# Row-normalised graph aggregation with residual and layer normalisation

A Trainium2 kernel in raw Bass, and a series of changes to it. Each change is traced through the code, then its result is given.

The kernel walks 32 row tiles of `adj`, each held as four quarters of 32 rows, with two alternating slots for most per-tile buffers. The scalar engine counts positive entries with a Sign activation and scales rows by the root of the count, the vector engine adds the mask and transposes 32×32 blocks into `incT`, and the tensor engine multiplies them with `x` into `edge[s]`. From tile 2 on, 26 of the 32 blocks are split into a rounded high part and a low remainder in `inc_split`, made by the scalar and gpsimd engines, while 6 blocks stay in fp32. The vector engine then divides by the degree, adds the residual and normalises each row, and the sync engine stores it. Every hand-over between engines is a counted semaphore wait written in the code.

## The reference

~~~python
import numpy as np
import jax
import jax.numpy as jnp
def _softmax(x, axis=-1):
    return jax.nn.softmax(x, axis=axis)
def _gelu(x):
    return jax.nn.gelu(x, approximate=True)
def _silu(x):
    return jax.nn.silu(x)
def _sigmoid(x):
    return jax.nn.sigmoid(x)
def _layernorm(x, axis=-1, eps=1e-05):
    m = jnp.mean(x, axis=axis, keepdims=True)
    v = jnp.var(x, axis=axis, keepdims=True)
    return (x - m) / jnp.sqrt(v + eps)
def _scatter_add(tgt, idx, src, axis=0):
    return tgt.at[idx].add(src)
def _segment_sum(src, seg, n):
    return jax.ops.segment_sum(src, seg, n)
kernel_name = 'mk_adj_resnorm_d1_adj_r2_c579a3'
def setup_inputs(seed: int=0):
    np.random.seed(seed)
    _w = jnp.asarray
    def _rec_inputs():
        import jax
        import jax.numpy as jnp
        _gk = jax.random.key(seed)
        x = -0.0002928 + 1 * jax.random.normal(jax.random.fold_in(_gk, 1), (4096, 256), jnp.float32)
        _a = jax.random.bernoulli(jax.random.fold_in(_gk, 2), 0.00195312, (4096, 4096))
        _a = jnp.logical_or(_a, jnp.swapaxes(_a, -1, -2))
        _a = jnp.logical_or(_a, jnp.eye(4096, dtype=bool))
        _af = _a.astype(jnp.float32)
        _af = _af * jax.random.uniform(jax.random.fold_in(_gk, 3), (4096, 4096), jnp.float32, 0.05, 5.41998)
        adj = _af
        return (x, adj)
    x, adj = _rec_inputs()
    def _L0_gnn_setup():
        import jax, jax.numpy as jnp
        import numpy as np
        N = 4096
        D = 256
        EPS = 1e-12
        key = jax.random.key(seed)
        k1, k2 = jax.random.split(key)
        cur = jax.random.normal(k1, (N, D), dtype=jnp.float32)
        incidence_m = jax.random.normal(k2, (N, N), dtype=jnp.float32)
        return {'cur': cur, 'incidence_m': incidence_m}
    _L0_gnn_all = _L0_gnn_setup()
    _L0_gnn_in = {k: v for k, v in _L0_gnn_all.items() if k in ()}
    del _L0_gnn_all
    return {'x': x, 'adj': adj}
def reference(x, adj):
    import jax
    import jax.numpy as jnp
    def _L0_gnn_ref(cur, incidence_m):
        import jax, jax.numpy as jnp
        import numpy as np
        N = 4096
        D = 256
        EPS = 1e-12
        mask = incidence_m > 0
        head = jax.lax.stop_gradient(mask.astype(incidence_m.dtype))
        head = head / jnp.maximum(jnp.sqrt(jnp.sum(head * head, axis=-1, keepdims=True)), EPS)
        inc = incidence_m + head
        edge_fea = inc @ cur
        edge_degree = jnp.sum(inc, axis=-1, keepdims=True)
        return edge_fea / edge_degree
    x = _layernorm(x + _L0_gnn_ref(x, adj), axis=-1)
    return x
_drawn_inputs = setup_inputs
def setup_inputs(seed=0):
    import zlib
    import numpy as np
    out = dict(_drawn_inputs(seed))
    spreads = {}
    factors = {}
    for name, (base, spread) in spreads.items():
        noise = np.random.default_rng([zlib.crc32(name.encode()), seed]).standard_normal(out[name].shape)
        drawn = base * np.exp(spread * noise) if base else spread * noise
        out[name] = jnp.asarray(drawn.astype(out[name].dtype))
    for name, factor in factors.items():
        out[name] = (out[name] * factor).astype(out[name].dtype)
    return out
~~~

## The kernel

This version passes the check below.

~~~python
import concourse.bass as bass
from concourse import mybir
from contextlib import ExitStack
def gnn_resnorm_kernel(nc: bass.Bass, x: bass.AP, adj: bass.AP, out: bass.AP):
    fp32 = mybir.dt.float32
    fp32r = mybir.dt.float32r
    bf16 = mybir.dt.bfloat16
    ALU = mybir.AluOpType
    ACT = mybir.ActivationFunctionType
    P = 128
    N, D = x.shape
    TILES = N // P
    SQ = 32
    G = P // SQ
    COLS = N // G
    B = COLS // SQ
    NATIVE = 6
    SPLIT = B - NATIVE
    EPS = 1e-5
    SIGN_SCALE = 2.0 ** 60
    SIGN_BIAS = -2.0 ** -90
    FOUR_DMAS = 16 * G
    PORT_ORDER = [0, 2, 1, 3]
    adj_v = adj.rearrange("(t q r) (g c) -> t g r q c", q=G, r=SQ, g=G)
    x_v = x.rearrange("(g b j) d -> g j b d", g=G, j=SQ)
    x_rows = x.rearrange("(t p) d -> t p d", p=P)
    out_rows = out.rearrange("(t p) d -> t p d", p=P)
    ctx = ExitStack()
    with ctx:
        def sb(name, shape, dt):
            return ctx.enter_context(nc.sbuf_tensor(name, shape, dt))
        def pb(name, shape, dt):
            return ctx.enter_context(nc.psum_tensor(name, shape, dt))
        def sem(name):
            return ctx.enter_context(nc.semaphore(name))
        raw = sb("raw", [P, 2, G, COLS], fp32)
        inc = sb("inc", [P, G, COLS], fp32)
        incT = sb("incT", [P, 2, B, G, SQ], fp32)
        x_split = sb("x_split", [P, SPLIT, 2, D], fp32r)
        x_native = sb("x_native", [P, NATIVE, D], fp32)
        inc_split0 = sb("inc_split0", [P, 2, SPLIT, G, SQ], fp32r)
        with nc.sbuf_tensor("x_stage", [P, SPLIT, D], fp32) as x_stage:
            pass
        inc_split1 = sb("inc_split1", [P, 2, SPLIT, G, SQ], fp32r)
        inc_split = [inc_split0, inc_split1]
        rows = sb("rows", [P, 7, D], fp32)
        xres = rows[:, 0:2, :]
        y_main = rows[:, 2, :]
        y = rows[:, 3:5, :]
        result = rows[:, 5:7, :]
        sign_out = sb("sign_out", [P, COLS], bf16)
        part_sums = sb("part_sums", [P, 2, 2, G], fp32)
        count = sb("count", [P, 2, G], fp32)
        norm = sb("norm", [P, 2, G], fp32)
        half = sb("half", [P, G], fp32)
        minus_half = sb("minus_half", [P, 1], fp32)
        sign_bias = sb("sign_bias", [P, 1], fp32)
        table_load = sb("table_load", [P, 1], fp32)
        quad_sum = sb("quad_sum", [P, P], fp32)
        own_quarter = sb("own_quarter", [P, G], fp32)
        deg_pick = sb("deg_pick", [P, G], fp32)
        deg = sb("deg", [P, 1], fp32)
        rdeg = sb("rdeg", [P, 1], fp32)
        stats = sb("stats", [P, 6], fp32)
        stats_seen = sb("stats_seen", [P, 1], fp32)
        mean_var = sb("mean_var", [P, 2, 2], fp32)
        var_eps = sb("var_eps", [P, 2], fp32)
        rstd = sb("rstd", [P, 2], fp32)
        scaled = [pb(f"scaled{i}", [P, COLS], fp32) for i in range(2)]
        edge = [pb(f"edge{i}", [P, 512], fp32) for i in range(2)]
        sums = [pb(f"sums{i}", [P, 512], fp32) for i in range(2)]
        first_sums = [sums[0], sums[1], edge[0], edge[1]]
        raw_in = [[sem(f"raw_in{s}{k}") for k in range(G)] for s in range(2)]
        x_in = [sem(f"x_in{i}") for i in range(4)]
        x_native_in = sem("x_native_in")
        x_hi_by_act = sem("x_hi_by_act")
        x_lo_by_pool = sem("x_lo_by_pool")
        x_lo_by_dve = sem("x_lo_by_dve")
        xres_in = [sem(f"xres_in{s}") for s in range(2)]
        consts_ready = sem("consts_ready")
        const_step = sem("const_step")
        signs_ready = sem("signs_ready")
        first_summed = sem("first_summed")
        first_count = sem("first_count")
        first_norm = sem("first_norm")
        summed = sem("summed")
        count_ready = sem("count_ready")
        norm_ready = sem("norm_ready")
        scaled_ready = sem("scaled_ready")
        inc_ready = sem("inc_ready")
        incT_ready = sem("incT_ready")
        hi_by_act = sem("hi_by_act")
        hi_by_pool = sem("hi_by_pool")
        lo_by_pool = sem("lo_by_pool")
        native_done = sem("native_done")
        edge_ready = sem("edge_ready")
        dve_step = sem("dve_step")
        y_ready = sem("y_ready")
        var_ready = sem("var_ready")
        rstd_ready = sem("rstd_ready")
        result_ready = sem("result_ready")
        stored = [sem(f"stored{s}") for s in range(2)]
        block = ctx.enter_context(nc.Block())
        PAIRS = TILES // 2
        FIRST_SPLIT = 2
        X_AT = [0, 7, 14, 20, SPLIT]
        X_LO_POOL = [0, 1]
        X_LO_DVE = [2, 3]
        ACT_HI = [0, 3]
        POOL_HI = [1, 2]
        def x_part(c, h):
            return x_split[:, X_AT[c]:X_AT[c + 1], h, :]
        def x_staged(c):
            return x_stage[:, X_AT[c]:X_AT[c + 1], :]
        def hi_of(s, q):
            return inc_split[s][:, 0, :, q, :]
        def lo_of(s, q):
            return inc_split[s][:, 1, :, q, :]
        def steps_to(t):
            return 5 * t - FIRST_SPLIT if t >= FIRST_SPLIT else 4 * t
        def load_piece(eng, t, s, k, g):
            eng.dma_start(raw[SQ * g:SQ * (g + 1), s, k, :], adj_v[t, g, :, k, :]).then_inc(raw_in[s][k], 16)
        @block.sync
        def _(sp):
            def load_quarter(t, s, k, reuse):
                if reuse:
                    sp.wait_ge(inc_ready, G * t - 2 * G + k + 1)
                for g in PORT_ORDER:
                    load_piece(sp, t, s, k, g)
            def load_residual(t, s, reuse):
                if reuse:
                    sp.wait_ge(y_ready, t - 1)
                sp.dma_start(xres[:, s, :], x_rows[t]).then_inc(xres_in[s], 16)
            def store(t, s):
                sp.wait_ge(result_ready, t + 1)
                sp.dma_start(out_rows[t], result[:, s, :]).then_inc(stored[s], 16)
            for k in range(G):
                for g in (0, 1):
                    load_piece(sp, 0, 0, k, g)
            for g in PORT_ORDER:
                sp.dma_start(x_native[SQ * g:SQ * (g + 1), :, :], x_v[g, :, SPLIT:B, :]).then_inc(x_native_in, 16)
            for k in range(G):
                load_quarter(1, 1, k, False)
            for c in range(4):
                for g in PORT_ORDER:
                    sp.dma_start(x_stage[SQ * g:SQ * (g + 1), X_AT[c]:X_AT[c + 1], :],
                                 x_v[g, :, X_AT[c]:X_AT[c + 1], :]).then_inc(x_in[c], 16)
            for s in range(2):
                load_residual(s, s, False)
            for s in range(2):
                for k in range(G):
                    load_quarter(2 + s, s, k, True)
            with sp.Fori(2, PAIRS) as u:
                for s in range(2):
                    t = 2 * u + s
                    for k in range(G):
                        load_quarter(t, s, k, True)
                    store(t - 4, s)
                    load_residual(t - 2, s, True)
            for s in range(2):
                store(TILES - 4 + s, s)
                load_residual(TILES - 2 + s, s, True)
            for s in range(2):
                store(TILES - 2 + s, s)
            for s in range(2):
                sp.wait_ge(stored[s], 16 * PAIRS)
        @block.scalar
        def _(act):
            def sign_quarter(t, s, u, q, first=False, reuse=True):
                act.wait_ge(raw_in[s][q], (u + 1) * FOUR_DMAS)
                if not first:
                    act.wait_ge(signs_ready, G * t + q)
                if q == 0 and reuse:
                    act.wait_ge(summed, t - 2)
                nc.scalar.activation(sign_out[:, :], raw[:, s, q, :], ACT.Sign, scale=SIGN_SCALE,
                                     bias=sign_bias[:, 0:1], accum_out=part_sums[:, s, 1, q:q + 1]).then_inc(signs_ready, 1)
            def scale_quarter(t, s, q, first=False):
                if first:
                    act.wait_ge(first_norm, q + 1)
                elif q == 0:
                    act.wait_ge(norm_ready, t)
                if not first or q >= 2:
                    act.wait_ge(inc_ready, G * t + q - 1)
                nc.scalar.mul(scaled[q % 2][:, :], raw[:, s, q, :], norm[:, s, q:q + 1]).then_inc(scaled_ready, 1)
            def round_quarter(t, s, q, reuse=True, staged=False):
                if reuse:
                    act.wait_ge(edge_ready, t - 1)
                if staged:
                    act.wait_ge(x_lo_by_pool, len(X_LO_POOL))
                    act.wait_ge(x_lo_by_dve, len(X_LO_DVE))
                act.wait_ge(incT_ready, G * t + q + 1)
                nc.scalar.copy(hi_of(s, q), incT[:, s, 0:SPLIT, q, :]).then_inc(hi_by_act, 1)
            def split_x_hi(c):
                act.wait_ge(x_in[c], FOUR_DMAS)
                nc.scalar.copy(x_part(c, 0), x_staged(c)).then_inc(x_hi_by_act, 1)
            def tile(t, s, u, signs1=True, signs2=True, reuse=True, staged=False):
                scale_quarter(t, s, 2)
                if signs1:
                    sign_quarter(t + 1, 1 - s, u + s, 2)
                    sign_quarter(t + 1, 1 - s, u + s, 3)
                round_quarter(t, s, 0, reuse, staged)
                scale_quarter(t, s, 3)
                if signs2:
                    sign_quarter(t + 2, s, u + 1, 0)
                if signs1:
                    scale_quarter(t + 1, 1 - s, 0)
                if signs2:
                    sign_quarter(t + 2, s, u + 1, 1)
                if signs1:
                    scale_quarter(t + 1, 1 - s, 1)
                round_quarter(t, s, 3, reuse, staged)
            for k in range(G):
                for g in (2, 3):
                    load_piece(act, 0, 0, k, g)
            act.wait_ge(consts_ready, 1)
            nc.scalar.activation(table_load[:, :], sign_bias[:, :], ACT.Sign)
            sign_quarter(0, 0, 0, 0, first=True, reuse=False)
            sign_quarter(0, 0, 0, 1, reuse=False)
            scale_quarter(0, 0, 0, first=True)
            sign_quarter(0, 0, 0, 2, reuse=False)
            scale_quarter(0, 0, 1, first=True)
            sign_quarter(0, 0, 0, 3, reuse=False)
            scale_quarter(0, 0, 2, first=True)
            scale_quarter(0, 0, 3, first=True)
            for q in range(G):
                sign_quarter(1, 1, 0, q, reuse=False)
            for q in range(G):
                scale_quarter(1, 1, q)
            for c in range(4):
                split_x_hi(c)
            for q in range(G):
                sign_quarter(2, 0, 1, q, reuse=False)
            scale_quarter(2, 0, 0)
            scale_quarter(2, 0, 1)
            sign_quarter(3, 1, 1, 0)
            sign_quarter(3, 1, 1, 1)
            tile(2, 0, 1, reuse=False)
            tile(3, 1, 1, staged=True)
            with act.Fori(2, PAIRS - 1) as u:
                tile(2 * u, 0, u)
                tile(2 * u + 1, 1, u)
            tile(TILES - 2, 0, PAIRS - 1, signs2=False)
            tile(TILES - 1, 1, PAIRS - 1, signs1=False, signs2=False)
        @block.gpsimd
        def _(pool):
            nc.gpsimd.memset(quad_sum[:, :], 0.0).then_inc(const_step, 1)
            nc.gpsimd.memset(half[:, :], 0.5)
            nc.gpsimd.memset(minus_half[:, :], -0.5)
            nc.gpsimd.memset(sign_bias[:, :], SIGN_BIAS)
            nc.gpsimd.memset(own_quarter[:, :], 0.0).then_inc(const_step, 1)
            pool.wait_ge(const_step, 2)
            for g in range(G):
                v = quad_sum[:, :].rearrange("p (g j) -> p g j", g=G)
                nc.gpsimd.affine_select(out=v, in_=v, compare_op=ALU.not_equal, fill=0.5, base=-SQ * g,
                                        pattern=[[0, G], [-1, SQ]], channel_multiplier=1).then_inc(const_step, 1)
                pool.wait_ge(const_step, 3 + g)
            for g in range(G):
                last = nc.gpsimd.memset(own_quarter[SQ * g:SQ * (g + 1), g:g + 1], 2.0)
            last.then_inc(consts_ready, 1)
            def norm_of(t, s):
                pool.wait_ge(count_ready, t)
                nc.gpsimd.tensor_tensor(norm[:, s, :], count[:, s, :], half[:, :], ALU.pow).then_inc(norm_ready, 1)
            def rstd_of(t, s):
                pool.wait_ge(var_ready, t + 1)
                nc.gpsimd.tensor_tensor(rstd[:, s:s + 1], var_eps[:, s:s + 1], minus_half[:, :],
                                        ALU.pow).then_inc(rstd_ready, 1)
            def low_quarter(t, s, q, reuse=False, behind=None):
                if reuse:
                    pool.wait_ge(edge_ready, t - 1)
                if behind is not None:
                    pool.wait_ge(incT_ready, G * t + behind + 1)
                t_split = t - FIRST_SPLIT
                if q in ACT_HI:
                    pool.wait_ge(hi_by_act, len(ACT_HI) * t_split + ACT_HI.index(q) + 1)
                else:
                    pool.wait_ge(hi_by_pool, len(POOL_HI) * t_split + POOL_HI.index(q) + 1)
                nc.gpsimd.tensor_tensor(lo_of(s, q), incT[:, s, 0:SPLIT, q, :], hi_of(s, q).bitcast(fp32),
                                        ALU.subtract).then_inc(lo_by_pool, 1)
            def round_quarter(t, s, q):
                nc.gpsimd.tensor_scalar(hi_of(s, q), incT[:, s, 0:SPLIT, q, :], 1.0, 1.0,
                                        ALU.mult, ALU.mult).then_inc(hi_by_pool, 1)
            def split_x_lo(c):
                pool.wait_ge(x_hi_by_act, c + 1)
                nc.gpsimd.tensor_tensor(x_part(c, 1), x_staged(c), x_part(c, 0).bitcast(fp32),
                                        ALU.subtract).then_inc(x_lo_by_pool, 1)
            def tile(t, s, reuse=True, staged=False, more=True):
                if more:
                    norm_of(t + 1, 1 - s)
                if staged:
                    pool.wait_ge(x_hi_by_act, len(X_AT) - 1)
                    pool.wait_ge(x_lo_by_dve, len(X_LO_DVE))
                low_quarter(t, s, 0, reuse, behind=1)
                round_quarter(t, s, 1)
                rstd_of(t - 2, s)
                low_quarter(t, s, 1, behind=2)
                round_quarter(t, s, 2)
                low_quarter(t, s, 2)
                low_quarter(t, s, 3)
            for q in range(G):
                pool.wait_ge(first_count, q + 1)
                nc.gpsimd.tensor_tensor(norm[:, 0, q:q + 1], count[:, 0, q:q + 1], half[:, 0:1],
                                        ALU.pow).then_inc(first_norm, 1)
            norm_of(1, 1)
            for c in X_LO_POOL:
                split_x_lo(c)
            norm_of(2, 0)
            tile(2, 0, reuse=False)
            tile(3, 1, staged=True)
            with pool.Fori(2, PAIRS - 1) as u:
                tile(2 * u, 0)
                tile(2 * u + 1, 1)
            tile(TILES - 2, 0)
            tile(TILES - 1, 1, more=False)
            for s in range(2):
                rstd_of(TILES - 2 + s, s)
        @block.vector
        def _(dve):
            def split_x_lo(c):
                dve.wait_ge(x_hi_by_act, c + 1)
                nc.vector.tensor_tensor(x_part(c, 1), x_staged(c), x_part(c, 0).bitcast(fp32),
                                        ALU.subtract).then_inc(x_lo_by_dve, 1)
            def first_count_of(q):
                dve.wait_ge(first_summed, q + 1)
                nc.vector.tensor_scalar(count[:, 0, q:q + 1], first_sums[q][:, 0:1], float(N // 2), 1.0,
                                        ALU.add, ALU.max).then_inc(first_count, 1)
            def count_of(t, s):
                dve.wait_ge(summed, t)
                nc.vector.tensor_scalar(count[:, s, :], sums[s][:, G:2 * G], float(N // 2), 1.0,
                                        ALU.add, ALU.max).then_inc(count_ready, 1)
            def inc_quarter(t, s, q, reuse=True, reuse_deg=True):
                if reuse:
                    dve.wait_ge(incT_ready, G * t - G + q + 1)
                if reuse_deg and q == 0:
                    dve.wait_ge(summed, t)
                dve.wait_ge(scaled_ready, G * t + q + 1)
                nc.vector.scalar_tensor_tensor(inc[:, q, :], raw[:, s, q, :], 0.0, scaled[q % 2][:, :],
                                               ALU.is_gt, ALU.add,
                                               accum_out=part_sums[:, s, 0, q:q + 1]).then_inc(inc_ready, 1)
            def transpose_quarter(t, s, q, slot_split=True, reuse_slot=True):
                if q == 0:
                    if slot_split:
                        dve.wait_ge(lo_by_pool, G * (t - FIRST_SPLIT) - G)
                    elif reuse_slot:
                        dve.wait_ge(edge_ready, t - 1)
                    if slot_split:
                        dve.wait_ge(native_done, t - 1 - FIRST_SPLIT)
                dve.wait_ge(inc_ready, G * t + q + 1)
                nc.vector.transpose(incT[:, s, :, q, :],
                                    inc[:, q, :].rearrange("p (b j) -> p b j", j=SQ)).then_inc(incT_ready, 1)
            def residual(t, s, u, native=False):
                def step(ins):
                    ins.then_inc(dve_step, 1)
                def after(k):
                    dve.wait_ge(dve_step, steps_to(t) + k - (1 if native and k > 2 else 0))
                dve.wait_ge(summed, t + 2)
                step(nc.vector.scalar_tensor_tensor(deg_pick[:, :], sums[s][:, 0:G], 1.0, own_quarter[:, :],
                                                    ALU.mult, ALU.mult, accum_out=deg[:, :]))
                yield
                after(1)
                step(nc.vector.reciprocal(rdeg[:, :], deg[:, :]))
                yield
                dve.wait_ge(edge_ready, t + 1)
                dve.wait_ge(xres_in[s], 16 * (u + 1))
                after(2)
                if native:
                    nc.vector.scalar_tensor_tensor(y[:, s, :], edge[s][:, 0:D], rdeg[:, :], xres[:, s, :],
                                                   ALU.mult, ALU.add).then_inc(y_ready, 1)
                else:
                    step(nc.vector.scalar_tensor_tensor(y_main[:, :], edge[s][:, D:2 * D], rdeg[:, :], xres[:, s, :],
                                                        ALU.mult, ALU.add))
                    yield
                    after(3)
                    nc.vector.scalar_tensor_tensor(y[:, s, :], edge[s][:, 0:D], rdeg[:, :], y_main[:, :],
                                                   ALU.mult, ALU.add).then_inc(y_ready, 1)
                yield
                dve.wait_ge(y_ready, t + 1)
                step(nc.vector.bn_stats(stats[:, :], y[:, s, :]))
                yield
                after(4)
                nc.vector.tensor_copy(stats_seen[:, :], stats[:, 0:1])
                step(nc.vector.bn_aggr(mean_var[:, s, :], stats[:, :]))
                yield
                after(5)
                nc.vector.tensor_scalar(var_eps[:, s:s + 1], mean_var[:, s, 1:2], EPS, None,
                                        ALU.add).then_inc(var_ready, 1)
                yield
            def normalise(t, s, u, reuse):
                dve.wait_ge(rstd_ready, t + 1)
                if reuse:
                    dve.wait_ge(stored[s], 16 * u)
                nc.vector.tensor_scalar(result[:, s, :], y[:, s, :], mean_var[:, s, 0:1], rstd[:, s:s + 1],
                                        ALU.subtract, ALU.mult).then_inc(result_ready, 1)
            def tile(t, s, u, native=False, slot_split=True, norm_before=True, reuse_result=True, more=True):
                steps = residual(t - 2, s, u - 1, native)
                inc_quarter(t, s, 0)
                next(steps, None)
                if norm_before:
                    normalise(t - 3, 1 - s, u - 2 + s, reuse_result)
                inc_quarter(t, s, 1)
                next(steps, None)
                transpose_quarter(t, s, 0, slot_split)
                next(steps, None)
                inc_quarter(t, s, 2)
                next(steps, None)
                if more:
                    count_of(t + 1, 1 - s)
                transpose_quarter(t, s, 1, slot_split)
                next(steps, None)
                inc_quarter(t, s, 3)
                next(steps, None)
                transpose_quarter(t, s, 2, slot_split)
                next(steps, None)
                transpose_quarter(t, s, 3, slot_split)
            first_count_of(0)
            first_count_of(1)
            inc_quarter(0, 0, 0, False, False)
            first_count_of(2)
            transpose_quarter(0, 0, 0, False, False)
            inc_quarter(0, 0, 1, False, False)
            first_count_of(3)
            transpose_quarter(0, 0, 1, False, False)
            inc_quarter(0, 0, 2, False, False)
            transpose_quarter(0, 0, 2, False, False)
            inc_quarter(0, 0, 3, False, False)
            transpose_quarter(0, 0, 3, False, False)
            count_of(1, 1)
            for q in range(G):
                inc_quarter(1, 1, q, True, False)
                transpose_quarter(1, 1, q, False, False)
            for c in X_LO_DVE:
                split_x_lo(c)
            count_of(2, 0)
            tile(2, 0, 1, native=True, slot_split=False, norm_before=False)
            tile(3, 1, 1, native=True, slot_split=False, reuse_result=False)
            tile(4, 0, 2, reuse_result=False)
            tile(5, 1, 2)
            with dve.Fori(3, PAIRS - 1) as u:
                tile(2 * u, 0, u)
                tile(2 * u + 1, 1, u)
            tile(TILES - 2, 0, PAIRS - 1)
            tile(TILES - 1, 1, PAIRS - 1, more=False)
            normalise(TILES - 3, 1, PAIRS - 2, True)
            for s in range(2):
                for _ in residual(TILES - 2 + s, s, PAIRS - 1):
                    pass
                normalise(TILES - 2 + s, s, PAIRS - 1, True)
        @block.tensor
        def _(pe):
            def sum_first(q):
                pe.wait_ge(signs_ready, q + 1)
                nc.tensor.matmul(first_sums[q][:, 0:1], quad_sum[:, :], part_sums[:, 0, 1, q:q + 1],
                                 start=True, stop=True).then_inc(first_summed, 1)
            def sum_signs(t, s):
                pe.wait_ge(signs_ready, G * t + G)
                nc.tensor.matmul(sums[s][:, G:2 * G], quad_sum[:, :], part_sums[:, s, 1, :],
                                 start=True, stop=True).then_inc(summed, 1)
            def sum_quadrants(t, s, reuse=True, signs=True, first=False):
                pe.wait_ge(incT_ready, G * t + G)
                if signs:
                    pe.wait_ge(signs_ready, G * t + 3 * G)
                if first:
                    pe.wait_ge(first_count, G)
                else:
                    pe.wait_ge(count_ready, t)
                if reuse:
                    pe.wait_ge(dve_step, steps_to(t - 2) + 1)
                nc.tensor.matmul(sums[s][:, 0:2 * G], quad_sum[:, :],
                                 part_sums[:, s, :, :].rearrange("p k q -> p (k q)"),
                                 start=True, stop=True).then_inc(summed, 1)
            def native_matmul(s, b, x_of_b, start, stop):
                return nc.tensor.matmul(edge[s][:, 0:D], incT[:, s, b, :, :].rearrange("p q j -> p (q j)"), x_of_b,
                                        start=start, stop=stop)
            def native_tile(t, s, middle):
                pe.wait_ge(incT_ready, G * t + G)
                if t == 0:
                    pe.wait_ge(x_native_in, FOUR_DMAS)
                for n in range(NATIVE):
                    if n in middle:
                        middle[n]()
                    native_matmul(s, SPLIT + n, x_native[:, n, :], n == 0, False)
                for b in range(SPLIT):
                    if t == 0 and b in X_AT:
                        pe.wait_ge(x_in[X_AT.index(b)], FOUR_DMAS)
                    if NATIVE + b in middle:
                        middle[NATIVE + b]()
                    last = native_matmul(s, b, x_stage[:, b, :], False, b == SPLIT - 1)
                return last
            def native_products(t, s, signs):
                pe.wait_ge(incT_ready, G * t + G)
                pe.wait_ge(y_ready, t - 1)
                for n in range(NATIVE):
                    last = native_matmul(s, SPLIT + n, x_native[:, n, :], n == 0, False)
                    if n == SUMS_AT:
                        sum_quadrants(t, s, signs=signs)
                last.then_inc(native_done, 1)
            def split_products(t, s, first):
                pe.wait_ge(lo_by_pool, G * (t - FIRST_SPLIT) + G)
                if first:
                    pe.wait_ge(x_lo_by_pool, len(X_LO_POOL))
                    pe.wait_ge(x_lo_by_dve, len(X_LO_DVE))
                for b in range(SPLIT):
                    for c0, c1 in ((0, D), (D, 2 * D)) if b == 0 else ((0, 2 * D),):
                        nc.tensor.matmul(edge[s][:, c0:c1], inc_split[s][:, 0, b, :, :].rearrange("p q j -> p (q j)"),
                                         x_split[:, b, :, :].rearrange("p h d -> p (h d)")[:, c0:c1],
                                         start=False, stop=False)
                    last = nc.tensor.matmul(edge[s][:, D:2 * D], inc_split[s][:, 1, b, :, :].rearrange("p q j -> p (q j)"),
                                            x_split[:, b, 0, :], start=False, stop=(b == SPLIT - 1))
                last.then_inc(edge_ready, 1)
            SUMS_AT = 3
            def tile(t, s, signs=True, first=False):
                native_products(t, s, signs)
                split_products(t, s, first)
            pe.wait_ge(consts_ready, 1)
            for q in range(G):
                sum_first(q)
            native_tile(0, 0, {3: lambda: sum_signs(1, 1)}).then_inc(edge_ready, 1)
            native_tile(1, 1, {12: lambda: sum_quadrants(0, 0, reuse=False, first=True),
                               26: lambda: sum_quadrants(1, 1, reuse=False)}).then_inc(edge_ready, 1)
            tile(2, 0, first=True)
            tile(3, 1)
            with pe.Fori(2, PAIRS - 1) as u:
                for s in range(2):
                    tile(2 * u + s, s)
            tile(TILES - 2, 0, signs=False)
            tile(TILES - 1, 1, signs=False)
_INS = ["x", "adj"]
def kernel(**inputs):
    import numpy as _np
    import concourse.bacc as _bacc
    from concourse import mybir as _mybir
    from concourse.bass_utils import run_bass_kernel_spmd as _run
    nc = _bacc.Bacc("TRN2", target_bir_lowering=False, num_devices=1)
    arrays, args = {}, []
    for name in _INS:
        a = _np.ascontiguousarray(inputs[name])
        arrays[f"in_{name}_dram"] = a
        args.append(nc.dram_tensor(f"in_{name}_dram", a.shape, _mybir.dt.from_np(a.dtype), kind="ExternalInput").ap())
    shape = inputs["x"].shape
    args.append(nc.dram_tensor("out_0_dram", shape, _mybir.dt.float32, kind="ExternalOutput").ap())
    gnn_resnorm_kernel(nc, *args)
    r = _run(nc, [arrays], core_ids=[0])
    return r.results[0]["out_0_dram"]
~~~

## The check

Each version is built for the chip and then run in the instruction-level simulator with its race detector on. The run must end, and the outputs must be finite and agree with the reference within bounds. A version can fail by a data race (a PSUM bank conflict among them), a semaphore race, a deadlock, NaN or inf, wrong values, a read of memory that it has not written, or a refusal by the build. The simulator fills memory that was never written with NaN and refuses most reads of bytes that still belong to an earlier tile.

## Change 1, to the kernel above

~~~diff
--- before.py
+++ after.py
@@ -93,6 +93,7 @@
         hi_by_pool = sem("hi_by_pool")
         lo_by_pool = sem("lo_by_pool")
         native_done = sem("native_done")
+        hi_used = sem("hi_used")
         edge_ready = sem("edge_ready")
         dve_step = sem("dve_step")
         y_ready = sem("y_ready")
@@ -494,15 +495,20 @@
                         sum_quadrants(t, s, signs=signs)
                 last.then_inc(native_done, 1)
             def split_products(t, s, first):
-                pe.wait_ge(lo_by_pool, G * (t - FIRST_SPLIT) + G)
+                t_split = t - FIRST_SPLIT
+                pe.wait_ge(hi_by_act, len(ACT_HI) * (t_split + 1))
+                pe.wait_ge(hi_by_pool, len(POOL_HI) * (t_split + 1))
                 if first:
                     pe.wait_ge(x_lo_by_pool, len(X_LO_POOL))
                     pe.wait_ge(x_lo_by_dve, len(X_LO_DVE))
                 for b in range(SPLIT):
                     for c0, c1 in ((0, D), (D, 2 * D)) if b == 0 else ((0, 2 * D),):
-                        nc.tensor.matmul(edge[s][:, c0:c1], inc_split[s][:, 0, b, :, :].rearrange("p q j -> p (q j)"),
-                                         x_split[:, b, :, :].rearrange("p h d -> p (h d)")[:, c0:c1],
-                                         start=False, stop=False)
+                        last = nc.tensor.matmul(edge[s][:, c0:c1], inc_split[s][:, 0, b, :, :].rearrange("p q j -> p (q j)"),
+                                                x_split[:, b, :, :].rearrange("p h d -> p (h d)")[:, c0:c1],
+                                                start=False, stop=False)
+                last.then_inc(hi_used, 1)
+                pe.wait_ge(lo_by_pool, G * t_split + G)
+                for b in range(SPLIT):
                     last = nc.tensor.matmul(edge[s][:, D:2 * D], inc_split[s][:, 1, b, :, :].rearrange("p q j -> p (q j)"),
                                             x_split[:, b, 0, :], start=False, stop=(b == SPLIT - 1))
                 last.then_inc(edge_ready, 1)
~~~

The change makes `split_products` issue all high-part matmuls first, gated on `hi_by_act` and `hi_by_pool`, then the low-part ones, gated on `lo_by_pool`, and adds `hi_used`. Two things are to be checked: whether the new waits cover every `inc_split` quarter and `x_split` chunk the first loop reads, and whether the sums in `edge[s]` accumulate correctly in the new matmul order.

`ACT_HI = [0, 3]` and `POOL_HI = [1, 2]`, so each tile from tile 2 on adds 2 to `hi_by_act` and 2 to `hi_by_pool`, in queue order. The new waits ask for `2 * (t_split + 1)` of each, which only the four roundings of tile `t` complete. For `x_split`, the first split tile still waits for two low chunks from each engine. The low part of chunk 3 itself waited for `x_hi_by_act` at 4, so both halves of every chunk exist. Low quarters are read only in the second loop, behind `G * t_split + G`.

`edge[s]` is one 2 KiB bank. The native matmul with `n == 0` starts the group and clears the bank's written bits, as the Trainium skill's page "PSUM — Partial Sum Buffer" states. Columns `0:D` are set by it and keep adding. The `b == 0` matmul on `D:2 * D` is still the first there and overwrites; the 25 wider high matmuls and then 26 low ones add. `edge_ready` stays on the last matmul, and `hi_used` has no waiter.

Verdict: it passes the check.

Result: the version passed the check.

## Change 2, on top of change 1

~~~diff
--- before.py
+++ after.py
@@ -14,7 +14,7 @@
     G = P // SQ
     COLS = N // G
     B = COLS // SQ
-    NATIVE = 6
+    NATIVE = 4
     SPLIT = B - NATIVE
     EPS = 1e-5
     SIGN_SCALE = 2.0 ** 60
@@ -43,11 +43,10 @@
             pass
         inc_split1 = sb("inc_split1", [P, 2, SPLIT, G, SQ], fp32r)
         inc_split = [inc_split0, inc_split1]
-        rows = sb("rows", [P, 7, D], fp32)
+        rows = sb("rows", [P, 6, D], fp32)
         xres = rows[:, 0:2, :]
-        y_main = rows[:, 2, :]
-        y = rows[:, 3:5, :]
-        result = rows[:, 5:7, :]
+        y = rows[:, 2:4, :]
+        result = rows[:, 4:6, :]
         sign_out = sb("sign_out", [P, COLS], bf16)
         part_sums = sb("part_sums", [P, 2, 2, G], fp32)
         count = sb("count", [P, 2, G], fp32)
@@ -104,11 +103,11 @@
         block = ctx.enter_context(nc.Block())
         PAIRS = TILES // 2
         FIRST_SPLIT = 2
-        X_AT = [0, 7, 14, 20, SPLIT]
+        X_AT = [0, 7, 14, 21, SPLIT]
         X_LO_POOL = [0, 1]
         X_LO_DVE = [2, 3]
-        ACT_HI = [0, 3]
-        POOL_HI = [1, 2]
+        ACT_HI = [0, 2, 3]
+        POOL_HI = [1]
         def x_part(c, h):
             return x_split[:, X_AT[c]:X_AT[c + 1], h, :]
         def x_staged(c):
@@ -174,7 +173,7 @@
                 if q == 0 and reuse:
                     act.wait_ge(summed, t - 2)
                 nc.scalar.activation(sign_out[:, :], raw[:, s, q, :], ACT.Sign, scale=SIGN_SCALE,
-                                     bias=sign_bias[:, 0:1], accum_out=part_sums[:, s, 1, q:q + 1]).then_inc(signs_ready, 1)
+                                     bias=SIGN_BIAS, accum_out=part_sums[:, s, 1, q:q + 1]).then_inc(signs_ready, 1)
             def scale_quarter(t, s, q, first=False):
                 if first:
                     act.wait_ge(first_norm, q + 1)
@@ -205,6 +204,7 @@
                     sign_quarter(t + 2, s, u + 1, 0)
                 if signs1:
                     scale_quarter(t + 1, 1 - s, 0)
+                round_quarter(t, s, 2, reuse, staged)
                 if signs2:
                     sign_quarter(t + 2, s, u + 1, 1)
                 if signs1:
@@ -293,8 +293,7 @@
                 low_quarter(t, s, 0, reuse, behind=1)
                 round_quarter(t, s, 1)
                 rstd_of(t - 2, s)
-                low_quarter(t, s, 1, behind=2)
-                round_quarter(t, s, 2)
+                low_quarter(t, s, 1)
                 low_quarter(t, s, 2)
                 low_quarter(t, s, 3)
             for q in range(G):
@@ -367,11 +366,11 @@
                     nc.vector.scalar_tensor_tensor(y[:, s, :], edge[s][:, 0:D], rdeg[:, :], xres[:, s, :],
                                                    ALU.mult, ALU.add).then_inc(y_ready, 1)
                 else:
-                    step(nc.vector.scalar_tensor_tensor(y_main[:, :], edge[s][:, D:2 * D], rdeg[:, :], xres[:, s, :],
+                    step(nc.vector.scalar_tensor_tensor(y[:, s, :], edge[s][:, D:2 * D], rdeg[:, :], xres[:, s, :],
                                                         ALU.mult, ALU.add))
                     yield
                     after(3)
-                    nc.vector.scalar_tensor_tensor(y[:, s, :], edge[s][:, 0:D], rdeg[:, :], y_main[:, :],
+                    nc.vector.scalar_tensor_tensor(y[:, s, :], edge[s][:, 0:D], rdeg[:, :], y[:, s, :],
                                                    ALU.mult, ALU.add).then_inc(y_ready, 1)
                 yield
                 dve.wait_ge(y_ready, t + 1)
~~~

The change lowers `NATIVE` to 4, folds `y_main` into `y`, passes the Sign bias as a number, and moves the rounding of quarter 2 to the scalar engine. Two things are to be checked: whether `y[:, s, :]` is free when `residual` first writes it and ordered before its reuse, and whether the `hi_by_act` and `hi_by_pool` counts match the issued order of roundings.

Only the vector engine touches `y[:, s, :]`: `residual` writes it, `bn_stats` and `normalise` read it. The last reader of a slot is `normalise(t - 3, 1 - s, ...)`, issued one `tile` call before the `residual` that refills the slot; after the last `tile`, `normalise(TILES - 3, 1, ...)` likewise precedes the `residual` of tile 31. The refill stands behind `after(2)`, the completion of `reciprocal`, which follows that reader on a strict FIFO queue, so the slot is free. `after(3)` holds the second `scalar_tensor_tensor` until the first write is done; it updates the same elements in place, and `bn_stats` waits for its `y_ready`.

The scalar engine now rounds 0, 2, 3 in that order, matching `3 * t_split` plus 1, 2, 3. The gpsimd engine rounds quarter 1 only, matching `t_split + 1`. The rounding of quarter 2 waits for `incT_ready` at `G * t + 3`, so `low_quarter(t, s, 2)` is covered without `behind=2`. That transpose needs `scale_quarter(t, s, 3)`, issued earlier on the scalar queue, so no circle forms. `NATIVE = 4` still reaches `SUMS_AT = 3`, and `X_AT` ends at `SPLIT`, 28. The longer split buffers bring SBUF to 209664 bytes per partition, below the usable 208 KiB.

Verdict: it passes the check.

Result: the version passed the check.

## Change 3, on top of change 2

~~~diff
--- before.py
+++ after.py
@@ -43,10 +43,11 @@
             pass
         inc_split1 = sb("inc_split1", [P, 2, SPLIT, G, SQ], fp32r)
         inc_split = [inc_split0, inc_split1]
-        rows = sb("rows", [P, 6, D], fp32)
+        rows = sb("rows", [P, 7, D], fp32)
         xres = rows[:, 0:2, :]
-        y = rows[:, 2:4, :]
-        result = rows[:, 4:6, :]
+        y_main = rows[:, 2, :]
+        y = rows[:, 3:5, :]
+        result = rows[:, 5:7, :]
         sign_out = sb("sign_out", [P, COLS], bf16)
         part_sums = sb("part_sums", [P, 2, 2, G], fp32)
         count = sb("count", [P, 2, G], fp32)
@@ -183,9 +184,10 @@
                     act.wait_ge(inc_ready, G * t + q - 1)
                 nc.scalar.mul(scaled[q % 2][:, :], raw[:, s, q, :], norm[:, s, q:q + 1]).then_inc(scaled_ready, 1)
             def round_quarter(t, s, q, reuse=True, staged=False):
-                if reuse:
+                if reuse and not staged:
+                    act.wait_ge(hi_used, t - 1 - FIRST_SPLIT)
+                if staged:
                     act.wait_ge(edge_ready, t - 1)
-                if staged:
                     act.wait_ge(x_lo_by_pool, len(X_LO_POOL))
                     act.wait_ge(x_lo_by_dve, len(X_LO_DVE))
                 act.wait_ge(incT_ready, G * t + q + 1)
~~~

The change restores the separate `y_main` row and makes the scalar `round_quarter` wait on `hi_used` instead of `edge_ready`, except in the staged tile. Two things are to be checked: whether `hi_used` at `t - 1 - FIRST_SPLIT` means tile `t - 2`'s high-part matmuls have finished, and whether `low_quarter` of tile `t - 2` has read `hi_of(s, q)` before it is overwritten.

`split_products` adds 1 to `hi_used` per tile, on the high matmul of the last block, and its first call is for tile 2. After tile `t - 2` the count is `t - 2 - FIRST_SPLIT + 1`, which equals `t - 1 - FIRST_SPLIT`. Matmuls complete in program order, so that count means all high matmuls of tile `t - 2` have read `inc_split[s]`. The first tile to use the wait is 4, which asks for 1. Tile 3 is staged and keeps `edge_ready` at 2, so `x_stage` is no longer read by the native matmuls.

`low_quarter` of tile `t - 2` also reads `hi_of(s, q)`. The scalar `round_quarter` waits for `incT_ready` at `G * t + q + 1`. Transpose 0 of tile `t` was issued behind `lo_by_pool` at `G * (t - FIRST_SPLIT) - G`, that is `4t - 12`, the count after all four low quarters of tile `t - 2`. Those reads therefore precede the overwrite. The low half is written only by gpsimd, whose `low_quarter(t, s, 0, ...)` still waits for `edge_ready`. No instruction uses the restored `y_main` row, whose 1024 bytes bring SBUF to 210688 per partition, still below 208 KiB.

Verdict: it passes the check.

Result: the version passed the check.

## Change 4, to the kernel above

~~~diff
--- before.py
+++ after.py
@@ -22,7 +22,7 @@
     FOUR_DMAS = 16 * G
     PORT_ORDER = [0, 2, 1, 3]
     adj_v = adj.rearrange("(t q r) (g c) -> t g r q c", q=G, r=SQ, g=G)
-    x_v = x.rearrange("(g b j) d -> g j b d", g=G, j=SQ)
+    x_v = x.rearrange("(g j b) d -> g j b d", g=G, j=SQ)
     x_rows = x.rearrange("(t p) d -> t p d", p=P)
     out_rows = out.rearrange("(t p) d -> t p d", p=P)
     ctx = ExitStack()
@@ -346,7 +346,7 @@
                         dve.wait_ge(native_done, t - 1 - FIRST_SPLIT)
                 dve.wait_ge(inc_ready, G * t + q + 1)
                 nc.vector.transpose(incT[:, s, :, q, :],
-                                    inc[:, q, :].rearrange("p (b j) -> p b j", j=SQ)).then_inc(incT_ready, 1)
+                                    inc[:, q, :].rearrange("p (j b) -> p b j", j=SQ)).then_inc(incT_ready, 1)
             def residual(t, s, u, native=False):
                 def step(ins):
                     ins.then_inc(dve_step, 1)
~~~

The change swaps the order of `b` and `j` in the view `x_v` and in the view of `inc` that `transpose_quarter` reads. Two things are to be checked: whether each partition and block of `incT` still pairs with the matching row of `x` in every matmul, and whether `nc.vector.transpose` forms its 32×32 blocks from the strided view in view order.

With `x_v` as `"(g j b) d -> g j b d"`, partition `32g + j` and block `b` hold `x` row `1024g + 32j + b`. Both `x_native` and `x_stage` are loaded through `x_v`, and `x_split` is made from `x_stage`, so every right operand uses this numbering. On the other side, `inc` at partition `32g + r` and quarter `q` holds column `1024g + c`, and the new view takes `c = 32j + b`. After the block transpose, `incT[32g + j, s, b, q, r]` is the entry for column `1024g + 32j + b`. Each matmul pairs equal columns, and over `g`, `j`, `b` all 4096 occur once. The degree sums are taken before the transpose.

The input view has `b` outer with step 1 and `j` inner with step 32, both along the partition's free dimension. An operand is read as step and count pairs, so 32 consecutive stream elements are one `b` with all `j`. The output `incT[:, s, :, q, :]` also has 32 runs of 32, in the same `b` order. Each 32×32 block is thus formed from the intended elements.

Verdict: it passes the check.

Result: the version passed the check.

## Change 5, to the kernel above

~~~diff
--- before.py
+++ after.py
@@ -204,6 +204,7 @@
                     sign_quarter(t + 2, s, u + 1, 0)
                 if signs1:
                     scale_quarter(t + 1, 1 - s, 0)
+                round_quarter(t, s, 2, reuse, staged)
                 if signs2:
                     sign_quarter(t + 2, s, u + 1, 1)
                 if signs1:
@@ -292,8 +293,7 @@
                 low_quarter(t, s, 0, reuse, behind=1)
                 round_quarter(t, s, 1)
                 rstd_of(t - 2, s)
-                low_quarter(t, s, 1, behind=2)
-                round_quarter(t, s, 2)
+                low_quarter(t, s, 1)
                 low_quarter(t, s, 2)
                 low_quarter(t, s, 3)
             for q in range(G):
~~~

The change moves the rounding of quarter 2 from the gpsimd `tile` to the scalar `tile` and drops `behind=2` from `low_quarter(t, s, 1)`. Two things are to be checked: whether `hi_by_pool` reaches each count that `low_quarter` waits for under `POOL_HI`, and whether each `hi_by_act` count awaited under `ACT_HI` stands for the quarter then read.

`POOL_HI = [1, 2]` is unchanged, so `low_quarter` waits for `hi_by_pool` at `2 * t_split + 1` for quarter 1 and `2 * t_split + 2` for quarter 2. The gpsimd `tile` now holds a single `round_quarter(t, s, 1)`. At tile 2, `t_split` is 0: that rounding brings the count to 1, quarter 1 passes, and quarter 2 asks for 2. The next increment is the rounding of tile 3, behind this wait on the same queue. The gpsimd engine waits for itself.

The rest follows. `lo_by_pool` stops at 2, and `split_products` of tile 2 needs 4. `norm_of(4, 0)` is never reached, so `norm_ready` stays at 3 and the scalar engine stops before `scale_quarter` of tile 4; the vector engine then lacks `scaled_ready` 17.

The `ACT_HI` counts are a second fault. Three scalar roundings per tile meet a formula for two, so quarter 3's wait for 2 is met by the rounding of quarter 2. That wait stands behind the blocked one, so the queue stops first.

Verdict: it deadlocks.

Result: the version deadlocked.

~~~text
DeadlockException: Deadlock detected!
simulate(): machine quiescent with 11 timeline(s) still parked — deadlock:
  Core 0: PL waits for an instruction of its own.
  The program has branches, so an instruction said to be still to come may never run.
  Core 0: PL is stuck at I-749 (TensorTensor, kernel.py:278): hi_by_pool (Sem131) is 1 and must be >= 2. PL I-760 (TensorScalarPtr, kernel.py:281) would add 1, but comes 6 instructions after this wait, on the same engine; 4 more instructions would add to it.
  Core 0: SP is stuck at I-1990 (FusedRegOps, just before kernel.py:136): result_ready (Sem139) is 1 and must be >= 2. DVE I-1009 (TensorScalarPtr, kernel.py:391) would add 1, but comes 2 instructions after I-1005, where DVE is stuck; 8 more instructions would add to it.
[cut]
~~~

## Change 6, to the kernel above

~~~diff
--- before.py
+++ after.py
@@ -48,7 +48,7 @@
         y_main = rows[:, 2, :]
         y = rows[:, 3:5, :]
         result = rows[:, 5:7, :]
-        sign_out = sb("sign_out", [P, COLS], bf16)
+        sign_out = sb("sign_out", [P, COLS], fp32)
         part_sums = sb("part_sums", [P, 2, 2, G], fp32)
         count = sb("count", [P, 2, G], fp32)
         norm = sb("norm", [P, 2, G], fp32)
~~~

The change widens the SBUF buffer `sign_out` from bf16 to fp32, which doubles its bytes per partition. Two things are to be checked: whether all SBUF buffers still fit in a partition with the larger `sign_out`, and whether the sums that `accum_out` leaves in `part_sums` are the same with the wider output.

Per partition, `raw` takes 32768 bytes, `inc` 16384, `incT` 32768, `x_split` 53248, `x_native` 6144 and `rows` 7168. `inc_split0` takes 26624. `x_stage` is released at once by its `with` block, and it has the same 26624 bytes as `inc_split1`, so the two count once. The small buffers add 768. With `sign_out` at 4096 instead of 2048 the total is 206592, below the about 208 KiB that the Trainium skill's page "SBUF — State Buffer" gives as usable. The larger buffer fits.

`part_sums` is filled by `accum_out`, and the scalar engine accumulates its fp32 results, not the elements as stored. Each result is +1 or -1, which bf16 and fp32 both hold exactly, and 1024 of them sum exactly in fp32. No instruction reads `sign_out`. Its only writer is `sign_quarter`, whose calls after the first wait for `signs_ready` at `G * t + q`, the completion of the preceding one. The wider output changes neither the sums nor any order.

Verdict: it passes the check.

Result: the version passed the check.

## Change 7, to the kernel above

~~~diff
--- before.py
+++ after.py
@@ -48,7 +48,7 @@
         y_main = rows[:, 2, :]
         y = rows[:, 3:5, :]
         result = rows[:, 5:7, :]
-        sign_out = sb("sign_out", [P, COLS], bf16)
+        sign_out = pb("sign_out", [P, COLS], fp32)
         part_sums = sb("part_sums", [P, 2, 2, G], fp32)
         count = sb("count", [P, 2, G], fp32)
         norm = sb("norm", [P, 2, G], fp32)
~~~

The change moves `sign_out` from an SBUF buffer in bf16 to a PSUM buffer in fp32. Two things are to be checked: whether PSUM has room for `sign_out` beside `scaled`, `edge` and `sums`, and whether the scalar engine's writes to `sign_out` stay clear of banks that other engines access at the same time.

PSUM has 8 banks of 2 KiB per partition, 16 KiB in all. `COLS` is 1024, so `sign_out` as `[P, COLS]` in fp32 takes 4096 bytes, two banks. Each of the two `scaled` buffers has the same shape, which makes four banks more. `edge` and `sums` are two buffers each of `[P, 512]` fp32, one full bank apiece, four banks together. The demand is 2 + 4 + 2 + 2, ten banks for eight.

Allocation follows the code. `sign_out` now comes first, then `scaled` brings the use to six banks and `edge` to eight. Every PSUM buffer is entered into `ctx` and held for the whole kernel, so nothing is given back. The next line, which builds `sums`, asks for a ninth bank at `i` equal to 0, and the allocation cannot be met.

As for collisions, only `sign_quarter` names `sign_out`, from the scalar engine, and the buffer would fill two whole banks that no other engine addresses. That place is clear, but the build stops at `sums` before the kernel issues its first instruction.

Verdict: the build refuses it.

Result: the version was refused by the build.

~~~text
AssertionError: ran out of PSUM while allocating tensor sums0 (dt.float32[128, 512])
  line 540, in kernel: gnn_resnorm_kernel(nc, *args)
  line 71, in gnn_resnorm_kernel: sums = [pb(f"sums{i}", [P, 512], fp32) for i in range(2)]
  line 33, in pb: return ctx.enter_context(nc.psum_tensor(name, shape, dt))
~~~
